# Layer-normalised gated graph recurrence, then graph attention, with residual additions

A Trainium2 kernel in raw Bass, and a series of changes to it. Each change is traced through the code, then its result is given.

The kernel handles graphs in pairs of groups, four graphs to a group, and runs the first pair, a loop on each engine over the middle pairs, and the last pair with a schedule of its own that ends in `TAIL`. A setup block first transposes and multiplies the weights on the tensor engine, passing each result through a rotating list of PSUM banks, `banks`; the scalar engine then copies out a high part and the vector engine a low part, except that for `col` each copies one half. In the main block the tensor engine forms gate sums, transposes, scores and attention products, the scalar engine applies the nonlinear functions, the vector engine does the elementwise state and softmax work, GpSimd computes the normalisation factors, and the sync engine loads and stores. Every engine has its own instruction stream, and only semaphores order them; the awaited counts come from `per_group`, `per_chunk`, `per_gate` and similar functions of the pair p, group a and chunk or half.

## The inputs

The reference program's inputs, by name, type and shape:

~~~text
x: float32 [128, 128, 256]
adj: int32 [128, 128, 128]
L0_gnn_weight: float32 [3, 256, 256]
L0_gnn_w_ih: float32 [768, 256]
L0_gnn_w_hh: float32 [768, 256]
L0_gnn_b_ih: float32 [768]
L0_gnn_b_hh: float32 [768]
L1_gnn_W: float32 [256, 256]
L1_gnn_a: float32 [1, 512]
~~~

## The kernel

This version passes the check below. Parts that the changes do not touch are left out, as marked.

~~~python
from contextlib import ExitStack
import concourse.bass as bass
from concourse import mybir
F32 = mybir.dt.float32
F32R = mybir.dt.float32r
F16 = mybir.dt.float16
I32 = mybir.dt.int32
ALU = mybir.AluOpType
ACT = mybir.ActivationFunctionType
AX_X = mybir.AxisListType.X
P = 128
D = 256
KC = D // P
GROUP = 4
T = GROUP * P
LAYERS = 3
GATES = 3 * KC
ALPHA = 0.2
EPS = 1e-5
MASKED = -1e30
HSCALE = 2048.0
PSCALE = 16384.0
STEPS = ("hn0", "r0", "in0", "z0", "hn1", "r1", "in1", "z1")
SIDE = {
# ... lines 25 to 66 left out
    (5, 2): [("attend", 1, 0, -1), ("neighbours", 0, 0, 0, 1), ("stats_gnn", 1, 1)],
    (5, 3): [("residual", 0, 1, 0), ("attend", 1, 1, -1)],
    (5, 4): [("first_transpose", 0, 1, 1), ("update", 1, 2, 0, 0)],
    (5, 5): [("neighbours", 0, 0, 1, 1), ("stats_att", 0, 0)],
    (5, 6): [("apply_gnn", 1, 1)],
    (5, 7): [("split_gnn", 1, 1), ("apply_att", 0, 0)],
}
SETUP_SIDE = {
    9: [("stats_gnn", 0)],
    17: [("stats_gnn", 1), ("apply_gnn", 0), ("split_gnn", 0)],
    21: [("first_transpose", 0, 0)],
    22: [("neighbours", 0, 0)],
    23: [("first_transpose", 0, 1)],
    24: [("neighbours", 0, 1)],
}
HEAD = [("apply_gnn", 1), ("split_gnn", 1)]
LAST_SLOT_SIDE = {
    (5, 0): [("residual", 0, 0, 0), ("update", 0, 2, 1, 0)],
    (5, 1): [("gather", 1, 1, -1), ("attend", 1, 0, -1)],
    (5, 2): [("residual", 0, 1, 0), ("stats_att", 0, 0)],
    (5, 3): [("attend", 1, 1, -1)],
    (5, 4): [("update", 1, 2, 0, 0), ("apply_att", 0, 0)],
    (5, 5): [("split_att", 0, 0), ("dots", 0, 0, 0)],
    (5, 6): [("dots", 0, 1, 0)],
    (5, 7): [("scores", 0, 0)],
}
TAIL = [("update", 1, 2, 1), ("residual", 1, 0), ("softmax", 0), ("residual", 1, 1), ("stats_att", 1),
        ("probs_transpose", 0), ("gather", 0, 0), ("gather", 0, 1), ("apply_att", 1), ("attend", 0, 0),
        ("split_att", 1), ("dots", 1, 0), ("dots", 1, 1), ("scores", 1), ("softmax", 1),
        ("attend", 0, 1), ("probs_transpose", 1), ("gather", 1, 0), ("gather", 1, 1), ("attend", 1, 0),
        ("attend", 1, 1)]
def per_group(p, a):
    return p * 2 + a + 1
def per_chunk(p, a, c):
    return p * 4 + 2 * a + c + 1
def per_graph(p, a, b):
    return p * 8 + 4 * a + b + 1
def per_gate(p, a, layer, c):
    return p * 12 + 4 * layer + 2 * a + c + 1
def per_later_layer(p, a, layer, c):
    return p * 8 + 4 * (layer - 1) + 2 * a + c + 1
def per_load(p):
    return p * 16 + 16
def wait_reached(engine, semaphore, count):
    if not (isinstance(count, int) and count < 1):
        engine.wait_ge(semaphore, count)
def graph_blocks(nc, x, adj, weight, w_ih, w_hh, b_ih, b_hh, att_w, att_a, out):
# ... lines 114 to 117 left out
    with ctx:
        def sb(name, shape, dtype):
            return ctx.enter_context(nc.sbuf_tensor(name, shape, dtype))
        def sem(name):
            return ctx.enter_context(nc.semaphore(name))
# ... lines 123 to 135 left out
        quarter, per_d, eps, minus_half = (consts[:, i, :] for i in range(4))
        def both(name, shape, dtype):
            return [sb(f"{name}{a}", shape, dtype) for a in range(2)]
        x_in = both("x_in", [P, GROUP, D], F32)
# ... lines 140 to 149 left out
        def bank(name):
            return ctx.enter_context(nc.psum_tensor(name, [P, 512], F32))
        nb_bank, t_bank = bank("nb_bank"), bank("t_bank")
        KINDS = ("gnn", "att")
# ... lines 154 to 162 left out
        LN_STEPS = 10
# ... lines 164 to 170 left out
        def dram_group(view, index):
            return view[bass.ds(index, 1)].rearrange("n t b d -> (n t) b d")
        def exists(p):
            return not isinstance(p, int) or 0 <= p < pairs
        def load_gnn(sp, p, a):
            index = sp.snap(p * 2 + a)
            wait_reached(sp, relu_gnn_ready, per_group(p - 1, a))
            sp.dma_start(x_in[a][:], dram_group(x_v, index)).then_inc(x_in_loaded[a], 16)
            wait_reached(sp, adj_s_ready, per_group(p - 1, a))
            sp.dma_start(adj_in[a][:], dram_group(adj_v, index)).then_inc(adj_in_loaded[a], 16)
        def statistics(kind, source):
            for b in range(GROUP):
                last = nc.vector.bn_stats(stats[kind][:, b, :], source[:, b, :])
            last.then_inc(stats_ready[kind], 1)
        def stats_gnn(dve, p, a):
            dve.wait_ge(x_in_loaded[a], per_load(p))
            wait_reached(dve, ln_step["gnn"], (per_group(p, a) - 1) * LN_STEPS)
            statistics("gnn", x_in[a])
            dve.wait_ge(adj_in_loaded[a], per_load(p))
            wait_reached(dve, nb_done, per_gate(p - 1, a, 2, 1))
            nc.vector.tensor_scalar(adj_s[a][:], adj_in[a][:], 0.0, 1.0 / HSCALE, ALU.not_equal,
                                    ALU.mult).then_inc(adj_s_ready, 1)
        def split_gnn(dve, p, a):
            dve.wait_ge(first_h_hi_ready, per_group(p, a))
            for c in range(KC):
                last = nc.vector.scalar_tensor_tensor(h_lo[a][:, c], relu_gnn[:, :, c * P:(c + 1) * P], HSCALE,
                                                      h_hi[a][:, c], ALU.mult, ALU.subtract)
            last.then_inc(first_h_lo_ready, 1)
        def norm(kind, source, target, ready):
            rstd, shift = ln[kind][7], ln[kind][9]
            for b in range(GROUP):
                last = nc.scalar.activation(target[:, b, :], source[:, b, :], ACT.Relu,
                                            bias=shift[:, b:b + 1], scale=rstd[:, b:b + 1])
            last.then_inc(ready, 1)
        def apply_gnn(act, p, a):
            wait_reached(act, first_t_done, per_chunk(p, a, 0) - 1)
            wait_reached(act, first_h_lo_ready, per_group(p, a) - 1)
            act.wait_ge(ln_step["gnn"], per_group(p, a) * LN_STEPS)
            norm("gnn", x_in[a], relu_gnn, relu_gnn_ready)
            wait_reached(act, nb_done, per_gate(p - 1, a, 2, 1))
            act.wait_ge(relu_gnn_ready, per_group(p, a))
            for c in range(KC):
                last = nc.scalar.activation(h_hi[a][:, c], relu_gnn[:, :, c * P:(c + 1) * P], ACT.Copy,
                                            scale=HSCALE)
            last.then_inc(first_h_hi_ready, 1)
        def norm_factors(pool, kind, p, a, last_read):
# ... lines 217 to 230 left out
            pool.wait_ge(step, base + 4)
            nc.gpsimd.tensor_tensor(gap2_4, gap2, quarter, ALU.mult).then_inc(step, 1)
            pool.wait_ge(step, base + 6)
            nc.gpsimd.tensor_tensor(var, gap2_4, m2_d, ALU.add).then_inc(step, 1)
# ... lines 235 to 238 left out
            pool.wait_ge(step, base + 9)
            nc.gpsimd.tensor_tensor(shift, scaled, rstd, ALU.mult).then_inc(step, 1)
        def products(bank_ap, terms, start=True, stop=True):
            todo = [m for w_hi, w_lo, d_hi, d_lo in terms for m in ((w_hi, d_hi), (w_hi, d_lo), (w_lo, d_hi))]
            for i, (w, d) in enumerate(todo):
                last = nc.tensor.matmul(bank_ap, w, d, start=start and i == 0,
                                        stop=stop and i == len(todo) - 1)
            return last
        def group_transposes(source, blocks, target=t_bank):
            for b in range(GROUP):
                last = nc.tensor.transpose(target[:, b * P:(b + 1) * P], blocks(source, b), ident[:])
            return last
        def first_transpose_pe(pe, p, a, c):
            pe.wait_ge(relu_gnn_ready, per_group(p, a))
            wait_reached(pe, first_ht_lo_ready, per_chunk(p, a, c) - 1)
            wait_reached(pe, x1_ready, per_chunk(p - 1, a, c))
            group_transposes(relu_gnn, lambda s, b: s[:, b, c * P:(c + 1) * P]).then_inc(first_t_done, 1)
        def neighbours_pe(pe, p, a, layer, c):
# ... lines 257 to 269 left out
        def first_transpose_act(act, p, a, c):
            act.wait_ge(first_t_done, per_chunk(p, a, c))
            nc.scalar.activation(ht[a][:, c, :], t_bank[:], ACT.Copy)
            nc.scalar.activation(ht_hi[0][a][:, c, :], t_bank[:], ACT.Copy).then_inc(first_ht_hi_ready, 1)
        def neighbours_act(act, p, a, layer, c):
            act.wait_ge(nb_done, per_gate(p, a, layer, c))
            nc.scalar.activation(nb_hi[a][:, c, :], nb_bank[:], ACT.Copy).then_inc(nb_hi_ready, 1)
        def low_part(lo, whole, hi, ready):
            nc.vector.tensor_tensor(lo, whole, hi.bitcast(F32), ALU.subtract).then_inc(ready, 1)
        def first_transpose_dve(dve, p, a, c):
            dve.wait_ge(first_ht_hi_ready, per_chunk(p, a, c))
            low_part(ht_lo[0][a][:, c, :], t_bank[:], ht_hi[0][a][:, c, :], first_ht_lo_ready)
        def neighbours_dve(dve, p, a, layer, c):
            dve.wait_ge(nb_hi_ready, per_gate(p, a, layer, c))
            low_part(nb_lo[a][:, c, :], nb_bank[:], nb_hi[a][:, c, :], nb_lo_ready)
        with ExitStack() as setup:
            def tmp(name, shape, dtype=F32):
                return setup.enter_context(nc.sbuf_tensor(name, shape, dtype))
            raw_ih = tmp("raw_ih", [P, GATES, D])
            raw_hh = tmp("raw_hh", [P, GATES, D])
            raw_w = tmp("raw_w", [P, LAYERS, KC, D])
            raw_att = tmp("raw_att", [P, KC, D])
            att_col = tmp("att_col", [P, 2, KC])
            ih_hi = tmp("ih_hi", [P, KC, 3 * D], F32R)
            ih_lo = tmp("ih_lo", [P, KC, 3 * D], F32R)
            w_hi = tmp("w_hi", [P, LAYERS, KC, D], F32R)
            w_lo = tmp("w_lo", [P, LAYERS, KC, D], F32R)
            banks = [setup.enter_context(nc.psum_tensor(f"setup_bank{i}", [P, 512], F32)) for i in range(4)]
            LOADS = ("ih", "w", "hh", "att", "col", "bih", "bhh")
            loaded = {what: setup.enter_context(nc.semaphore(f"{what}_loaded")) for what in LOADS}
            ident_ready = setup.enter_context(nc.semaphore("ident_ready"))
            bank_full = setup.enter_context(nc.semaphore("bank_full"))
            hi_ready = setup.enter_context(nc.semaphore("hi_ready"))
            bank_read = setup.enter_context(nc.semaphore("bank_read"))
            bias_step = setup.enter_context(nc.semaphore("bias_step"))
            COLS = (slice(0, 2 * D), slice(2 * D, 3 * D))
            HALF = (slice(0, 3 * P), slice(3 * P, 6 * P))
            fills = [("ih", k, half) for k in range(KC) for half in range(2)]
            fills += [("w", (layer, k), 0) for layer in range(LAYERS) for k in range(KC)]
            transposed = len(fills)
            fills += [("wi", (0, k), part) for k in range(KC) for part in range(2)]
            fills += [("hh", k, part) for k in range(KC) for part in range(2)]
            fills += [("wi", (1, k), part) for k in range(KC) for part in range(2)]
            fills += [("att", k, 0) for k in range(KC)] + [("col", 0, 0)]
            fills += [("wi", (2, k), part) for k in range(KC) for part in range(2)]
            def setup_order(fill, side):
                for n, (what, where, which) in enumerate(fills):
                    fill(n, what, where, which)
                    for stage, *group in SETUP_SIDE.get(n, ()):
                        if stage in side:
                            side[stage](0, *group)
            def split_target(what, where, which):
                if what == "ih":
                    return ih_hi[:, where, HALF[which]], ih_lo[:, where, HALF[which]], 1.0
                if what == "w":
                    layer, e = where
                    return w_hi[:, layer, e, :], w_lo[:, layer, e, :], 1.0
                if what == "hh":
                    return wh_hi[:, where, COLS[which]], wh_lo[:, where, COLS[which]], (0.5 if which else 1.0)
                if what == "att":
                    return wa_hi[:, where, :], wa_lo[:, where, :], 1.0
                if what == "col":
                    return c12[:, 0, :], c12[:, 1, :], 1.0
                layer, k = where
                return wi_hi[:, layer, k, COLS[which]], wi_lo[:, layer, k, COLS[which]], 1.0
            with nc.Block() as block:
                @block.sync
                def _(sp):
                    sp.dma_start(raw_ih[:], w_ih.rearrange("(c p) e -> p c e", p=P)).then_inc(loaded["ih"], 16)
                    sp.dma_start(raw_w[:], weight.rearrange("l (c p) e -> p l c e", p=P)).then_inc(loaded["w"], 16)
                    load_gnn(sp, 0, 0)
                    sp.dma_start(raw_hh[:], w_hh.rearrange("(c p) e -> p c e", p=P)).then_inc(loaded["hh"], 16)
                    load_gnn(sp, 0, 1)
                    sp.dma_start(raw_att[:], att_w.rearrange("(c p) f -> p c f", p=P)).then_inc(loaded["att"], 16)
                    with nc.allow_non_contiguous_dma(reason="small vectors, once"):
                        sp.dma_start(att_col[:], att_a.rearrange("o (w k p) -> p (o w) k", w=2, p=P)).then_inc(loaded["col"], 16)
                        sp.dma_start(bih[:], b_ih.rearrange("(c p) -> p c", p=P)).then_inc(loaded["bih"], 16)
                        sp.dma_start(bhh[:], b_hh.rearrange("(c p) -> p c", p=P)).then_inc(loaded["bhh"], 16)
                @block.gpsimd
                def _(pool):
                    nc.gpsimd.memset(ident[:], 0.0).then_inc(ident_ready, 1)
                    nc.gpsimd.memset(quarter, 0.25)
                    nc.gpsimd.memset(per_d, 1.0 / D)
                    nc.gpsimd.memset(eps, EPS)
                    nc.gpsimd.memset(minus_half, -0.5).then_inc(ident_ready, 1)
                    pool.wait_ge(ident_ready, 2)
                    nc.gpsimd.affine_select(out=ident[:], in_=ident[:], compare_op=ALU.not_equal, fill=1.0, base=0,
                                            pattern=[[-1, P]], channel_multiplier=1).then_inc(ident_ready, 1)
                    setup_order(lambda *fill: None, {
                        "stats_gnn": lambda p, a: norm_factors(pool, "gnn", p, a, relu_gnn_ready)})
                @block.tensor
                def _(pe):
                    def fill(n, what, where, which):
                        bank = banks[n % 4]
                        if what != "wi":
                            pe.wait_ge(loaded[what], 16)
                        if n >= 4:
                            pe.wait_ge(bank_read, n - 3)
                        if what == "ih":
                            for j in range(3):
                                last = nc.tensor.transpose(bank[:, j * P:(j + 1) * P],
                                                           raw_ih[:, 3 * which + j, where * P:(where + 1) * P], ident[:])
                        elif what == "w":
                            layer, e = where
                            for j in range(KC):
                                last = nc.tensor.transpose(bank[:, j * P:(j + 1) * P],
                                                           raw_w[:, layer, j, e * P:(e + 1) * P], ident[:])
                        elif what == "hh":
                            for j in range(4 if which == 0 else 2):
                                last = nc.tensor.transpose(bank[:, j * P:(j + 1) * P],
                                                           raw_hh[:, 4 * which + j, where * P:(where + 1) * P], ident[:])
                        elif what == "att":
                            for j in range(KC):
                                last = nc.tensor.transpose(bank[:, j * P:(j + 1) * P],
                                                           raw_att[:, j, where * P:(where + 1) * P], ident[:])
                        elif what == "col":
                            for i in range(2):
                                for j in range(KC):
                                    last = nc.tensor.matmul(bank[:, i * D:(i + 1) * D],
                                                            att_col[:, i, j:j + 1].broadcast_to([P, P]),
                                                            raw_att[:, j, :], start=(j == 0), stop=(j == KC - 1))
                        else:
                            layer, k = where
                            cols = COLS[which]
                            pe.wait_ge(bank_read, transposed)
                            last = products(bank[:, 0:cols.stop - cols.start],
                                            [(w_hi[:, layer, e, k * P:(k + 1) * P], w_lo[:, layer, e, k * P:(k + 1) * P],
                                              ih_hi[:, e, cols], ih_lo[:, e, cols]) for e in range(KC)])
                        last.then_inc(bank_full, 1)
                    pe.wait_ge(ident_ready, 3)
                    setup_order(fill, {"first_transpose": lambda *which: first_transpose_pe(pe, *which),
                                       "neighbours": lambda p, a, c: neighbours_pe(pe, p, a, 0, c)})
                @block.scalar
                def _(act):
                    def fill(n, *which):
                        hi, _, scale = split_target(*which)
                        act.wait_ge(bank_full, n + 1)
                        nc.scalar.activation(hi, banks[n % 4][:, 0:hi.shape[-1]], ACT.Copy,
                                             scale=scale).then_inc(hi_ready, 1)
                    setup_order(fill, {"apply_gnn": lambda p, a: apply_gnn(act, p, a),
                                       "first_transpose": lambda *which: first_transpose_act(act, *which),
                                       "neighbours": lambda p, a, c: neighbours_act(act, p, a, 0, c)})
                @block.vector
                def _(dve):
                    def fill(n, *which):
                        hi, lo, scale = split_target(*which)
                        dve.wait_ge(hi_ready, n + 1)
                        if which[0] == "col":
                            nc.vector.tensor_copy(lo, banks[n % 4][:, D:2 * D]).then_inc(bank_read, 1)
                            return
                        nc.vector.scalar_tensor_tensor(lo, banks[n % 4][:, 0:lo.shape[-1]], scale, hi.bitcast(F32),
                                                       ALU.mult, ALU.subtract).then_inc(bank_read, 1)
                    setup_order(fill, {"stats_gnn": lambda p, a: stats_gnn(dve, p, a),
                                       "split_gnn": lambda p, a: split_gnn(dve, p, a),
                                       "first_transpose": lambda *which: first_transpose_dve(dve, *which),
                                       "neighbours": lambda p, a, c: neighbours_dve(dve, p, a, 0, c)})
                    for what in ("bih", "bhh"):
                        dve.wait_ge(loaded[what], 16)
                    nc.vector.tensor_tensor(b_rz[:], bih[:, 0:4], bhh[:, 0:4], ALU.add).then_inc(bias_step, 1)
                    dve.wait_ge(bias_step, 1)
                    nc.vector.tensor_scalar(b_rz[:], b_rz[:], 0.5, None, ALU.mult)
                    nc.vector.tensor_scalar(b_hn[:], bhh[:, 4:6], 0.5, None, ALU.mult)
# ... lines 432 to 450 left out
        pt_lo = sb("pt_lo", [P, GROUP, P], F16)
        row_max = sb("row_max", [P, GROUP], F32)
        minus_max = sb("minus_max", [P, GROUP], F32)
        row_sum = sb("row_sum", [P, GROUP], F32)
        row_inv = sb("row_inv", [P, GROUP], F32)
        hn_bank, r_bank, in_bank, z_bank = bank("hn_bank"), bank("r_bank"), bank("in_bank"), bank("z_bank")
        w_bank, s_bank = bank("w_bank"), bank("s_bank")
        def after_gates(p):
            return isinstance(p, int) and p == pairs - 1
        def gather_bank(p, half):
            return r_bank if after_gates(p) and half == 1 else s_bank
        def attend_bank(p, half):
            return (z_bank, nb_bank)[half] if after_gates(p) else w_bank
        x_res_loaded = [sem(f"x_res_loaded{a}") for a in range(2)]
        adj_att_loaded = [sem(f"adj_att_loaded{a}") for a in range(2)]
        out_stored = [sem(f"out_stored{a}") for a in range(2)]
        hn_done, r_done, in_done, z_done = sem("hn_done"), sem("r_done"), sem("in_done"), sem("z_done")
        t_done, res_t_done = sem("t_done"), sem("res_t_done")
        gather_done, s2_done, probs_t_done, attend_done = (sem("gather_done"), sem("s2_done"), sem("probs_t_done"),
# ... lines 470 to 506 left out
        with nc.Block() as block:
            @block.sync
            def _(sp):
                def store(p, a):
                    index = sp.snap(p * 2 + a)
                    sp.wait_ge(out_ready, per_chunk(p, a, 1))
                    sp.dma_start(dram_group(out_v, index), x_res[a][:]).then_inc(out_stored[a], 16)
                def load_att(p, a):
                    index = sp.snap(p * 2 + a)
                    wait_reached(sp, out_stored[a], per_load(p - 1))
                    sp.dma_start(x_res[a][:], dram_group(x_v, index)).then_inc(x_res_loaded[a], 16)
                    wait_reached(sp, mask_ready, per_group(p - 1, a))
                    sp.dma_start(adj_att[a][:], dram_group(adj_v, index)).then_inc(adj_att_loaded[a], 16)
                def pair(p):
                    for a in range(2):
                        if exists(p + 1):
                            load_gnn(sp, p + 1, a)
                    for a in range(2):
                        if exists(p - 1):
                            store(p - 1, a)
                        load_att(p, a)
                pair(0)
                with sp.Fori(1, pairs - 1) as p:
                    pair(p)
                pair(pairs - 1)
                for a in range(2):
                    store(pairs - 1, a)
                for a in range(2):
                    sp.wait_ge(out_stored[a], per_load(pairs - 1))
            @block.tensor
            def _(pe):
                def gate(p, a, layer, name, c):
# ... lines 539 to 545 left out
                    if name == "hn":
                        if c == 0 and layer == 0:
                            pe.wait_ge(first_ht_lo_ready, per_chunk(p, a, 1))
                        elif c == 0:
                            pe.wait_ge(ht_lo_ready, per_later_layer(p, a, layer, 1))
                        wait_reached(pe, hn_ready, n - 1)
                        products(hn_bank[:], from_h).then_inc(hn_done, 1)
                    elif name == "r":
                        wait_reached(pe, tanh_r_ready, n - 1)
                        products(r_bank[:], from_h, stop=False)
                        if c == 0:
                            pe.wait_ge(nb_lo_ready, per_gate(p, a, layer, 1))
                        products(r_bank[:], from_nb, start=False).then_inc(r_done, 1)
                    elif name == "in":
# ... lines 560 to 564 left out
                def columns_of(source, b):
                    return source[:, b * P:(b + 1) * P]
                def transpose(p, a, layer, c):
                    pe.wait_ge(h_ready, per_gate(p, a, layer - 1, c))
                    wait_reached(pe, h_lo_ready, per_later_layer(p, a, layer, c) - 1)
                    if layer == 1 and a == 0 and c == 0:
                        pe.wait_ge(first_ht_lo_ready, per_chunk(p, 1, 1))
                    group_transposes(ht[a][:, c, :], columns_of).then_inc(t_done, 1)
                def residual(p, a, c):
                    pe.wait_ge(h_ready, per_gate(p, a, LAYERS - 1, c))
                    wait_reached(pe, x1_ready, per_chunk(p, a, c) - 1)
                    if a == 0 and c == 0:
                        pe.wait_ge(h_lo_ready, per_later_layer(p, 1, 2, 1))
                    if exists(p + 1) and (a, c) != (0, 0):
                        before = (0, 0) if a == 0 else ((0, 1) if c == 0 else (1, 0))
                        pe.wait_ge(first_ht_lo_ready, per_chunk(p + 1, *before))
                    group_transposes(ht[a][:, c, :], columns_of).then_inc(res_t_done, 1)
                def scores(p, a):
                    pe.wait_ge(dots_ready, per_group(p, a))
                    wait_reached(pe, vt_lo_ready, per_chunk(p, a, 0) - 1)
                    for b in range(GROUP):
                        last = nc.tensor.transpose(s_bank[:, b * P:(b + 1) * P],
                                                   s12[a][:, b, 1:2].broadcast_to([P, P]), ident[:])
                    last.then_inc(s2_done, 1)
                def probs_transpose(p, a):
                    pe.wait_ge(prob_ready, per_group(p, a))
                    for b in range(GROUP):
                        last = nc.tensor.transpose(s_bank[:, b * P:(b + 1) * P], prob[:, b, :], ident[:])
                    last.then_inc(probs_t_done, 1)
                def gather(p, a, half):
                    n = per_chunk(p, a, half)
                    pe.wait_ge(u_lo_ready, per_group(p, a))
                    pe.wait_ge(pt_lo_ready, per_group(p, a))
                    if after_gates(p) and half == 1:
                        pe.wait_ge(tanh_r_ready, per_gate(p, 1, LAYERS - 1, 1))
                        if a == 1:
                            pe.wait_ge(vt_lo_ready, n - 2)
                    elif half == 1:
                        pe.wait_ge(vt_lo_ready, n - 1)
                    for k in range(KC):
                        for i in range(2):
# ... lines 606 to 610 left out
                    last.then_inc(gather_done, 1)
                def attend(p, a, half):
                    n = per_chunk(p, a, half)
                    pe.wait_ge(vt_lo_ready, n)
                    if after_gates(p) and a == 0:
                        pe.wait_ge(tanh_z_ready, per_gate(p, 1, LAYERS - 1, 1))
                        pe.wait_ge(nb_lo_ready, per_gate(p, 1, LAYERS - 1, 1))
                    else:
                        wait_reached(pe, out_ready, n - 2 if after_gates(p) else n - 1)
                    for i in range(2):
                        nodes = slice((2 * half + i) * P, (2 * half + i + 1) * P)
# ... lines 622 to 629 left out
            def _(act):
                def gate(p, a, layer, name, c):
                    n = per_gate(p, a, layer, c)
                    if name == "hn":
                        act.wait_ge(hn_done, n)
                        wait_reached(act, rn_ready, n - 2)
                        nc.scalar.activation(hn_b[c][:], hn_bank[:], ACT.Identity,
                                             bias=b_hn[:, c:c + 1]).then_inc(hn_ready, 1)
                    elif name == "r":
                        act.wait_ge(r_done, n)
                        wait_reached(act, rn_ready, n - 2)
                        nc.scalar.activation(tanh_r[c][:], r_bank[:], ACT.Tanh, bias=b_rz[:, c:c + 1],
                                             scale=0.5).then_inc(tanh_r_ready, 1)
                    elif name == "z":
                        act.wait_ge(n_pre_ready, n)
                        wait_reached(act, h_ready, n - 2)
                        nc.scalar.activation(n_out[c][:], n_pre[c][:], ACT.Tanh,
                                             bias=bih[:, 4 + c:5 + c]).then_inc(n_ready, 1)
                        act.wait_ge(z_done, n)
                        wait_reached(act, zdiff_ready, n - 2)
                        nc.scalar.activation(tanh_z[c][:], z_bank[:], ACT.Tanh, bias=b_rz[:, 2 + c:3 + c],
                                             scale=0.5).then_inc(tanh_z_ready, 1)
                def split_state(p, a, layer, c):
                    act.wait_ge(h_ready, per_gate(p, a, layer - 1, c))
                    nc.scalar.activation(ht_hi[layer % 2][a][:, c, :], ht[a][:, c, :],
                                         ACT.Copy).then_inc(ht_hi_ready, 1)
                def apply_att(p, a):
                    wait_reached(act, u_lo_ready, per_group(p, a) - 1)
                    wait_reached(act, dots_ready, per_group(p, a) - 1)
                    act.wait_ge(ln_step["att"], per_group(p, a) * LN_STEPS)
                    norm("att", x_res[a], relu_att, relu_att_ready)
                def split_att(p, a):
                    wait_reached(act, gather_done, per_chunk(p, 0, 0) - 1)
                    act.wait_ge(relu_att_ready, per_group(p, a))
                    nc.scalar.activation(u_hi[a][:], relu_att[:], ACT.Copy, scale=HSCALE).then_inc(u_hi_ready, 1)
                def transpose(p, a, layer, c):
                    act.wait_ge(t_done, per_later_layer(p, a, layer, c))
                    nc.scalar.activation(h_hi[a][:, c].rearrange("p b t -> p (b t)"), t_bank[:], ACT.Copy,
                                         scale=HSCALE).then_inc(h_hi_ready, 1)
                def softmax(p, a):
                    act.wait_ge(minus_max_ready, per_group(p, a))
                    wait_reached(act, probs_t_done, per_group(p, a) - 1)
                    for b in range(GROUP):
                        last = nc.scalar.activation(prob[:, b, :], score[:, b, :], ACT.Exp,
                                                    bias=minus_max[:, b:b + 1], accum_out=row_sum[:, b:b + 1])
                    last.then_inc(prob_ready, 1)
                def probs_transpose(p, a):
                    act.wait_ge(probs_t_done, per_group(p, a))
                    wait_reached(act, gather_done, per_chunk(p, a, 0) - 1)
                    nc.scalar.activation(pt_hi[:].rearrange("p b t -> p (b t)"), s_bank[:], ACT.Copy,
                                         scale=PSCALE).then_inc(pt_hi_ready, 1)
                def gather(p, a, half):
                    act.wait_ge(gather_done, per_chunk(p, a, half))
                    wait_reached(act, attend_done, per_chunk(p, a, 0) - 1)
                    nc.scalar.activation(vt_hi[:, :, 2 * P * half:2 * P * (half + 1)],
                                         gather_bank(p, half)[:].rearrange("p (k t) -> p k t", k=KC), ACT.Copy,
                                         scale=1.0 / (HSCALE * PSCALE)).then_inc(vt_hi_ready, 1)
# ... lines 687 to 693 left out
            def _(dve):
                def gate(p, a, layer, name, c):
                    n = per_gate(p, a, layer, c)
                    if name == "r":
                        dve.wait_ge(hn_ready, n)
                        dve.wait_ge(tanh_r_ready, n)
                        wait_reached(dve, n_ready, n - 2)
                        nc.vector.scalar_tensor_tensor(n_pre[c][:], tanh_r[c][:], 1.0, hn_b[c][:], ALU.add,
                                                       ALU.mult).then_inc(rn_ready, 1)
                    elif name == "in":
                        dve.wait_ge(rn_ready, n)
                        dve.wait_ge(in_done, n)
                        nc.vector.tensor_tensor(n_pre[c][:], n_pre[c][:], in_bank[:], ALU.add).then_inc(n_pre_ready, 1)
                def update(p, a, layer, c):
                    n = per_gate(p, a, layer, c)
                    dve.wait_ge(n_ready, n)
                    wait_reached(dve, h_ready, n - 2)
                    nc.vector.tensor_tensor(diff[c][:], ht[a][:, c, :], n_out[c][:], ALU.subtract).then_inc(diff_ready, 1)
                    dve.wait_ge(diff_ready, n)
                    dve.wait_ge(tanh_z_ready, n)
                    nc.vector.scalar_tensor_tensor(diff[c][:], tanh_z[c][:], 1.0, diff[c][:], ALU.add,
                                                   ALU.mult).then_inc(zdiff_ready, 1)
                    dve.wait_ge(zdiff_ready, n)
                    nc.vector.scalar_tensor_tensor(ht[a][:, c, :], diff[c][:], 0.5, n_out[c][:], ALU.mult,
                                                   ALU.add).then_inc(h_ready, 1)
                def split_state(p, a, layer, c):
                    q = layer % 2
                    dve.wait_ge(ht_hi_ready, per_later_layer(p, a, layer, c))
                    low_part(ht_lo[q][a][:, c, :], ht[a][:, c, :], ht_hi[q][a][:, c, :], ht_lo_ready)
                def stats_att(p, a):
                    dve.wait_ge(x1_ready, per_chunk(p, a, 1))
                    wait_reached(dve, ln_step["att"], (per_group(p, a) - 1) * LN_STEPS)
                    statistics("att", x_res[a])
                def transpose(p, a, layer, c):
                    dve.wait_ge(h_hi_ready, per_later_layer(p, a, layer, c))
                    nc.vector.scalar_tensor_tensor(h_lo[a][:, c].rearrange("p b t -> p (b t)"), t_bank[:], HSCALE,
                                                   h_hi[a][:, c].rearrange("p b t -> p (b t)"), ALU.mult,
                                                   ALU.subtract).then_inc(h_lo_ready, 1)
                def residual(p, a, c):
                    dve.wait_ge(x_res_loaded[a], per_load(p))
                    dve.wait_ge(res_t_done, per_chunk(p, a, c))
                    part = x_res[a][:, :, c * P:(c + 1) * P]
                    nc.vector.tensor_tensor(part, part, t_bank[:].rearrange("p (b t) -> p b t", b=GROUP),
                                            ALU.add).then_inc(x1_ready, 1)
                def split_att(p, a):
                    dve.wait_ge(u_hi_ready, per_group(p, a))
                    wait_reached(dve, gather_done, per_chunk(p, 0, 0) - 1)
                    nc.vector.scalar_tensor_tensor(u_lo[a][:], relu_att[:], HSCALE, u_hi[a][:], ALU.mult,
                                                   ALU.subtract).then_inc(u_lo_ready, 1)
                def dots(p, a, half):
                    for b in (2 * half, 2 * half + 1):
                        for i in range(2):
# ... lines 746 to 749 left out
                        last.then_inc(dots_ready, 1)
                def scores(p, a):
                    n = per_group(p, a)
                    dve.wait_ge(adj_att_loaded[a], per_load(p))
                    wait_reached(dve, probs_t_done, n - 1)
                    nc.vector.tensor_scalar(prob[:], adj_att[a][:], 0.0, MASKED, ALU.is_equal,
                                            ALU.mult).then_inc(mask_ready, 1)
                    dve.wait_ge(s2_done, n)
                    wait_reached(dve, prob_ready, n - 1)
                    nc.vector.tensor_tensor(score[:], s_bank[:].rearrange("p (b t) -> p b t", b=GROUP),
                                            s12[a][:, :, 0:1].broadcast_to([P, GROUP, P]),
                                            ALU.add).then_inc(sum_ready, 1)
                    dve.wait_ge(sum_ready, n)
                    nc.vector.scalar_tensor_tensor(score[:], score[:], ALPHA, score[:], ALU.mult,
                                                   ALU.max).then_inc(leaky_ready, 1)
                    dve.wait_ge(leaky_ready, n)
                    dve.wait_ge(mask_ready, n)
                    nc.vector.tensor_tensor(score[:], score[:], prob[:], ALU.add).then_inc(masked_ready, 1)
                    dve.wait_ge(masked_ready, n)
                    nc.vector.tensor_reduce(row_max[:], score[:], AX_X, ALU.max).then_inc(max_ready, 1)
                    dve.wait_ge(max_ready, n)
                    nc.vector.tensor_scalar(minus_max[:], row_max[:], -1.0, None, ALU.mult).then_inc(minus_max_ready, 1)
                def probs_transpose(p, a):
                    n = per_group(p, a)
                    dve.wait_ge(prob_ready, n)
                    nc.vector.reciprocal(row_inv[:], row_sum[:]).then_inc(inv_ready, 1)
                    dve.wait_ge(inv_ready, n)
                    nc.vector.scalar_tensor_tensor(row_scale[a][:], row_max[:], 0.5 * MASKED, row_inv[:], ALU.is_gt,
                                                   ALU.mult).then_inc(row_scale_ready, 1)
                    dve.wait_ge(pt_hi_ready, n)
                    nc.vector.scalar_tensor_tensor(pt_lo[:].rearrange("p b t -> p (b t)"), s_bank[:], PSCALE,
                                                   pt_hi[:].rearrange("p b t -> p (b t)"), ALU.mult,
                                                   ALU.subtract).then_inc(pt_lo_ready, 1)
                def gather(p, a, half):
                    dve.wait_ge(vt_hi_ready, per_chunk(p, a, half))
                    part = slice(2 * P * half, 2 * P * (half + 1))
                    nc.vector.scalar_tensor_tensor(vt_lo[:, :, part],
                                                   gather_bank(p, half)[:].rearrange("p (k t) -> p k t", k=KC),
                                                   1.0 / (HSCALE * PSCALE), vt_hi[:, :, part].bitcast(F32),
                                                   ALU.mult, ALU.subtract).then_inc(vt_lo_ready, 1)
                def attend(p, a, half):
                    dve.wait_ge(attend_done, per_chunk(p, a, half))
                    dve.wait_ge(row_scale_ready, per_group(p, a))
                    for i in range(2):
# ... lines 794 to 807 left out
            def _(pool):
                all_pairs(pool, lambda *step: None, {
                    "stats_gnn": lambda p, a: norm_factors(pool, "gnn", p, a, relu_gnn_ready),
                    "stats_att": lambda p, a: norm_factors(pool, "att", p, a, relu_att_ready)})
_INS = ["x", "adj", "L0_gnn_weight", "L0_gnn_w_ih", "L0_gnn_w_hh", "L0_gnn_b_ih", "L0_gnn_b_hh", "L1_gnn_W",
        "L1_gnn_a"]
def kernel(**inputs):
# ... lines 815 to 820 left out
    for name in _INS:
        a = _np.ascontiguousarray(inputs[name])
        arrays[f"in_{name}_dram"] = a
        args.append(nc.dram_tensor(f"in_{name}_dram", a.shape, _mybir.dt.from_np(a.dtype), kind="ExternalInput").ap())
    out = nc.dram_tensor("out_dram", inputs["x"].shape, _mybir.dt.float32, kind="ExternalOutput").ap()
# ... lines 826 to 829 left out
~~~

## The check

Each version is built for the chip and then run in the instruction-level simulator with its race detector on. The run must end, and the outputs must be finite and agree with the reference within bounds. A version can fail by a data race (a PSUM bank conflict among them), a semaphore race, a deadlock, NaN or inf, wrong values, a read of memory that it has not written, or a refusal by the build. The simulator fills memory that was never written with NaN and refuses most reads of bytes that still belong to an earlier tile.

## Change 1, to the kernel above

~~~diff
--- before.py
+++ after.py
@@ -88,13 +88,12 @@
     (5, 4): [("update", 1, 2, 0, 0), ("apply_att", 0, 0)],
     (5, 5): [("split_att", 0, 0), ("dots", 0, 0, 0)],
     (5, 6): [("dots", 0, 1, 0)],
-    (5, 7): [("scores", 0, 0)],
 }
-TAIL = [("update", 1, 2, 1), ("residual", 1, 0), ("softmax", 0), ("residual", 1, 1), ("stats_att", 1),
-        ("probs_transpose", 0), ("gather", 0, 0), ("gather", 0, 1), ("apply_att", 1), ("attend", 0, 0),
-        ("split_att", 1), ("dots", 1, 0), ("dots", 1, 1), ("scores", 1), ("softmax", 1),
-        ("attend", 0, 1), ("probs_transpose", 1), ("gather", 1, 0), ("gather", 1, 1), ("attend", 1, 0),
-        ("attend", 1, 1)]
+TAIL = [("update", 1, 2, 1), ("residual", 1, 0), ("residual", 1, 1), ("stats_att", 1), ("scores", 0),
+        ("apply_att", 1), ("split_att", 1), ("softmax", 0), ("dots", 1, 0), ("dots", 1, 1),
+        ("probs_transpose", 0), ("scores", 1), ("gather", 0, 0), ("gather", 0, 1), ("softmax", 1),
+        ("attend", 0, 0), ("attend", 0, 1), ("probs_transpose", 1), ("gather", 1, 0), ("gather", 1, 1),
+        ("attend", 1, 0), ("attend", 1, 1)]
 def per_group(p, a):
     return p * 2 + a + 1
 def per_chunk(p, a, c):
@@ -295,7 +294,7 @@
             w_hi = tmp("w_hi", [P, LAYERS, KC, D], F32R)
             w_lo = tmp("w_lo", [P, LAYERS, KC, D], F32R)
             banks = [setup.enter_context(nc.psum_tensor(f"setup_bank{i}", [P, 512], F32)) for i in range(4)]
-            LOADS = ("ih", "w", "hh", "att", "col", "bih", "bhh")
+            LOADS = ("ih", "ih_tail", "w", "hh", "att", "col", "bih", "bhh")
             loaded = {what: setup.enter_context(nc.semaphore(f"{what}_loaded")) for what in LOADS}
             ident_ready = setup.enter_context(nc.semaphore("ident_ready"))
             bank_full = setup.enter_context(nc.semaphore("bank_full"))
@@ -304,7 +303,7 @@
             bias_step = setup.enter_context(nc.semaphore("bias_step"))
             COLS = (slice(0, 2 * D), slice(2 * D, 3 * D))
             HALF = (slice(0, 3 * P), slice(3 * P, 6 * P))
-            fills = [("ih", k, half) for k in range(KC) for half in range(2)]
+            fills = [("ih", k, half) for half in range(2) for k in range(KC)]
             fills += [("w", (layer, k), 0) for layer in range(LAYERS) for k in range(KC)]
             transposed = len(fills)
             fills += [("wi", (0, k), part) for k in range(KC) for part in range(2)]
@@ -335,7 +334,10 @@
             with nc.Block() as block:
                 @block.sync
                 def _(sp):
-                    sp.dma_start(raw_ih[:], w_ih.rearrange("(c p) e -> p c e", p=P)).then_inc(loaded["ih"], 16)
+                    ih_v = w_ih.rearrange("(c p) e -> p c e", p=P)
+                    for half in range(2):
+                        sp.dma_start(raw_ih[:, 3 * half:3 * half + 3], ih_v[:, 3 * half:3 * half + 3]).then_inc(
+                            loaded["ih_tail" if half else "ih"], 16)
                     sp.dma_start(raw_w[:], weight.rearrange("l (c p) e -> p l c e", p=P)).then_inc(loaded["w"], 16)
                     load_gnn(sp, 0, 0)
                     sp.dma_start(raw_hh[:], w_hh.rearrange("(c p) e -> p c e", p=P)).then_inc(loaded["hh"], 16)
@@ -362,7 +364,7 @@
                     def fill(n, what, where, which):
                         bank = banks[n % 4]
                         if what != "wi":
-                            pe.wait_ge(loaded[what], 16)
+                            pe.wait_ge(loaded["ih_tail" if what == "ih" and which else what], 16)
                         if n >= 4:
                             pe.wait_ge(bank_read, n - 3)
                         if what == "ih":
@@ -457,6 +459,8 @@
         w_bank, s_bank = bank("w_bank"), bank("s_bank")
         def after_gates(p):
             return isinstance(p, int) and p == pairs - 1
+        def scores_bank(p, a):
+            return hn_bank if after_gates(p) and a == 1 else s_bank
         def gather_bank(p, half):
             return r_bank if after_gates(p) and half == 1 else s_bank
         def attend_bank(p, half):
@@ -581,9 +585,12 @@
                     group_transposes(ht[a][:, c, :], columns_of).then_inc(res_t_done, 1)
                 def scores(p, a):
                     pe.wait_ge(dots_ready, per_group(p, a))
-                    wait_reached(pe, vt_lo_ready, per_chunk(p, a, 0) - 1)
+                    if after_gates(p) and a == 1:
+                        pe.wait_ge(hn_ready, per_gate(p, 1, LAYERS - 1, 1))
+                    else:
+                        wait_reached(pe, vt_lo_ready, per_chunk(p, a, 0) - 1)
                     for b in range(GROUP):
-                        last = nc.tensor.transpose(s_bank[:, b * P:(b + 1) * P],
+                        last = nc.tensor.transpose(scores_bank(p, a)[:, b * P:(b + 1) * P],
                                                    s12[a][:, b, 1:2].broadcast_to([P, P]), ident[:])
                     last.then_inc(s2_done, 1)
                 def probs_transpose(p, a):
@@ -756,7 +763,7 @@
                                             ALU.mult).then_inc(mask_ready, 1)
                     dve.wait_ge(s2_done, n)
                     wait_reached(dve, prob_ready, n - 1)
-                    nc.vector.tensor_tensor(score[:], s_bank[:].rearrange("p (b t) -> p b t", b=GROUP),
+                    nc.vector.tensor_tensor(score[:], scores_bank(p, a)[:].rearrange("p (b t) -> p b t", b=GROUP),
                                             s12[a][:, :, 0:1].broadcast_to([P, GROUP, P]),
                                             ALU.add).then_inc(sum_ready, 1)
                     dve.wait_ge(sum_ready, n)
~~~

The change reorders `TAIL`, moves `scores` for group 0 there, gives the last pair's group-1 scores `hn_bank`, and loads and transposes `raw_ih` in two halves. Two things are to be checked: whether `probs_transpose` for group 1 overwrites `s_bank` only after group 0's `gather` result is read out, and whether the `hn_ready` wait covers the last gate read of `hn_bank`.

In the last pair `gather_bank` sends half 0 of each group to `s_bank` and half 1 to `r_bank`. For half 0 of group 0 the scalar engine reads `s_bank` into `vt_hi`. The vector engine waits for that on `vt_hi_ready`, reads the bank into `vt_lo`, and raises `vt_lo_ready` to 4p + 1. `("attend", 0, 0)` stands before `("probs_transpose", 1)` in `TAIL`, and its tensor side has `pe.wait_ge(vt_lo_ready, n)` with n = 4p + 1. The Trainium skill's TensorE page states that matmuls start and complete in program order, so group 1's transposes write `s_bank` after both reads.

The scalar engine's "hn" gate step reads `hn_bank` and adds 1 to `hn_ready`: 3 layers, 2 groups and 2 chunks make 12 per pair. `per_gate(p, 1, LAYERS - 1, 1)` is 12p + 8 + 2 + 1 + 1 = 12p + 12, the count of the final read. Both `scores` functions take the bank from `scores_bank(p, a)`.

In setup, rows 0 to 2 of `raw_ih` go with `loaded["ih"]` and rows 3 to 5 with `loaded["ih_tail"]`, as each fill waits.

Verdict: it passes the check.

Result: the version passed the check.

## Change 2, on top of change 1

~~~diff
--- before.py
+++ after.py
@@ -73,11 +73,13 @@
 }
 SETUP_SIDE = {
     9: [("stats_gnn", 0)],
-    17: [("stats_gnn", 1), ("apply_gnn", 0), ("split_gnn", 0)],
-    21: [("first_transpose", 0, 0)],
-    22: [("neighbours", 0, 0)],
-    23: [("first_transpose", 0, 1)],
-    24: [("neighbours", 0, 1)],
+    13: [("apply_gnn", 0)],
+    17: [("split_gnn", 0)],
+    19: [("stats_gnn", 1)],
+    22: [("first_transpose", 0, 0)],
+    23: [("neighbours", 0, 0)],
+    25: [("first_transpose", 0, 1)],
+    27: [("neighbours", 0, 1)],
 }
 HEAD = [("apply_gnn", 1), ("split_gnn", 1)]
 LAST_SLOT_SIDE = {
@@ -86,13 +88,12 @@
     (5, 2): [("residual", 0, 1, 0), ("stats_att", 0, 0)],
     (5, 3): [("attend", 1, 1, -1)],
     (5, 4): [("update", 1, 2, 0, 0), ("apply_att", 0, 0)],
-    (5, 5): [("split_att", 0, 0), ("dots", 0, 0, 0)],
-    (5, 6): [("dots", 0, 1, 0)],
+    (5, 5): [("split_att", 0, 0)],
 }
-TAIL = [("update", 1, 2, 1), ("residual", 1, 0), ("residual", 1, 1), ("stats_att", 1), ("scores", 0),
-        ("apply_att", 1), ("split_att", 1), ("softmax", 0), ("dots", 1, 0), ("dots", 1, 1),
+TAIL = [("update", 1, 2, 1), ("residual", 1, 0), ("residual", 1, 1), ("stats_att", 1), ("dots", 0, 0),
+        ("dots", 0, 1), ("scores", 0), ("apply_att", 1), ("split_att", 1), ("softmax", 0), ("dots", 1, 0), ("dots", 1, 1),
         ("probs_transpose", 0), ("scores", 1), ("gather", 0, 0), ("gather", 0, 1), ("softmax", 1),
-        ("attend", 0, 0), ("attend", 0, 1), ("probs_transpose", 1), ("gather", 1, 0), ("gather", 1, 1),
+        ("attend", 0, 0), ("probs_transpose", 1), ("attend", 0, 1), ("gather", 1, 0), ("gather", 1, 1),
         ("attend", 1, 0), ("attend", 1, 1)]
 def per_group(p, a):
     return p * 2 + a + 1
@@ -293,7 +294,7 @@
             ih_lo = tmp("ih_lo", [P, KC, 3 * D], F32R)
             w_hi = tmp("w_hi", [P, LAYERS, KC, D], F32R)
             w_lo = tmp("w_lo", [P, LAYERS, KC, D], F32R)
-            banks = [setup.enter_context(nc.psum_tensor(f"setup_bank{i}", [P, 512], F32)) for i in range(4)]
+            banks = [setup.enter_context(nc.psum_tensor(f"setup_bank{i}", [P, 512], F32)) for i in range(6)]
             LOADS = ("ih", "ih_tail", "w", "hh", "att", "col", "bih", "bhh")
             loaded = {what: setup.enter_context(nc.semaphore(f"{what}_loaded")) for what in LOADS}
             ident_ready = setup.enter_context(nc.semaphore("ident_ready"))
@@ -307,10 +308,10 @@
             fills += [("w", (layer, k), 0) for layer in range(LAYERS) for k in range(KC)]
             transposed = len(fills)
             fills += [("wi", (0, k), part) for k in range(KC) for part in range(2)]
+            fills += [("wi", (1, k), part) for k in range(KC) for part in range(2)]
             fills += [("hh", k, part) for k in range(KC) for part in range(2)]
-            fills += [("wi", (1, k), part) for k in range(KC) for part in range(2)]
+            fills += [("wi", (2, k), part) for k in range(KC) for part in range(2)]
             fills += [("att", k, 0) for k in range(KC)] + [("col", 0, 0)]
-            fills += [("wi", (2, k), part) for k in range(KC) for part in range(2)]
             def setup_order(fill, side):
                 for n, (what, where, which) in enumerate(fills):
                     fill(n, what, where, which)
@@ -362,11 +363,11 @@
                 @block.tensor
                 def _(pe):
                     def fill(n, what, where, which):
-                        bank = banks[n % 4]
+                        bank = banks[n % len(banks)]
                         if what != "wi":
                             pe.wait_ge(loaded["ih_tail" if what == "ih" and which else what], 16)
-                        if n >= 4:
-                            pe.wait_ge(bank_read, n - 3)
+                        if n >= len(banks):
+                            pe.wait_ge(bank_read, n + 1 - len(banks))
                         if what == "ih":
                             for j in range(3):
                                 last = nc.tensor.transpose(bank[:, j * P:(j + 1) * P],
@@ -406,7 +407,7 @@
                     def fill(n, *which):
                         hi, _, scale = split_target(*which)
                         act.wait_ge(bank_full, n + 1)
-                        nc.scalar.activation(hi, banks[n % 4][:, 0:hi.shape[-1]], ACT.Copy,
+                        nc.scalar.activation(hi, banks[n % len(banks)][:, 0:hi.shape[-1]], ACT.Copy,
                                              scale=scale).then_inc(hi_ready, 1)
                     setup_order(fill, {"apply_gnn": lambda p, a: apply_gnn(act, p, a),
                                        "first_transpose": lambda *which: first_transpose_act(act, *which),
~~~

The change uses six setup banks, reorders the setup fills and their side work, and moves `dots` for group 0 into the tail schedule and a `probs_transpose` within it. Two things are to be checked: whether the tensor, scalar and vector `fill` functions address the same entry of `banks` for every `n`, and whether `s_bank` is fully read before `probs_transpose` for group 1 writes it between the two `attend` steps.

`fills` holds `ih` at 0 to 3, `w` at 4 to 9, and `("wi", (0, 0), 0)` at 10. The tensor and scalar engines use `banks[n % len(banks)]`, which is n % 6, while the vector engine's `fill` still has `banks[n % 4]`. They part at fill 4: the result lies in `banks[4]` and the vector engine reads `banks[0]`. Fills 4 to 9 read 256 columns of entries where an `ih` fill wrote 3 × 128 = 384, so those reads take another fill's data, with no wait between those of fills 4 to 7 and the tensor engine's fills 6 to 9 there, but every column that they read has been written.

Fill 10 is a `COLS[0]` part of 512 columns, written to `banks[4]`. The vector engine reads 512 columns of `banks[10 % 4]`, entry 2. That entry got columns 0 to 383 from fill 2 and 0 to 255 from fill 8. The next fill placed there is 14, and the vector engine waits only for `hi_ready` at 11. Nothing that this read waits for has written columns 384 to 511, so it reads them unwritten.

The `s_bank` place is in order: `attend` for (0, 0) waits for `vt_lo_ready` at 4p + 1, after both reads of half 0, and half 1 is in `r_bank`.

Verdict: it reads memory that it has not written, or goes out of bounds.

Result: the version read memory that it had not written, or went out of bounds.

~~~text
RuntimeError: Attempt to read data for psum tensor setup_bank2 (id: 5) accessed memory that's partially uninitialized
~~~

## Change 3, on top of change 1

~~~diff
--- before.py
+++ after.py
@@ -303,7 +303,7 @@
             bias_step = setup.enter_context(nc.semaphore("bias_step"))
             COLS = (slice(0, 2 * D), slice(2 * D, 3 * D))
             HALF = (slice(0, 3 * P), slice(3 * P, 6 * P))
-            fills = [("ih", k, half) for half in range(2) for k in range(KC)]
+            fills = [("ih", k, half) for k in range(KC) for half in range(2)]
             fills += [("w", (layer, k), 0) for layer in range(LAYERS) for k in range(KC)]
             transposed = len(fills)
             fills += [("wi", (0, k), part) for k in range(KC) for part in range(2)]
@@ -334,10 +334,7 @@
             with nc.Block() as block:
                 @block.sync
                 def _(sp):
-                    ih_v = w_ih.rearrange("(c p) e -> p c e", p=P)
-                    for half in range(2):
-                        sp.dma_start(raw_ih[:, 3 * half:3 * half + 3], ih_v[:, 3 * half:3 * half + 3]).then_inc(
-                            loaded["ih_tail" if half else "ih"], 16)
+                    sp.dma_start(raw_ih[:], w_ih.rearrange("(c p) e -> p c e", p=P)).then_inc(loaded["ih"], 16)
                     sp.dma_start(raw_w[:], weight.rearrange("l (c p) e -> p l c e", p=P)).then_inc(loaded["w"], 16)
                     load_gnn(sp, 0, 0)
                     sp.dma_start(raw_hh[:], w_hh.rearrange("(c p) e -> p c e", p=P)).then_inc(loaded["hh"], 16)
~~~

The change loads `raw_ih` with a single DMA again and restores the earlier order of the `ih` fills, leaving the tensor engine's `fill` as it is. Two things are to be checked: whether all engines take the `ih` fills in one order with matching targets, and whether every semaphore that the tensor engine's `fill` waits on for `ih` receives its increment of 16.

`setup_order` walks one list for every engine, now (k 0, half 0), (k 0, half 1), (k 1, half 0), (k 1, half 1). The tensor engine transposes rows `3 * which + j` for three values of j, and `split_target` sends the result to `HALF[which]`, 384 columns, for the scalar and vector engines alike. The order and the targets agree.

The single DMA ends in `.then_inc(loaded["ih"], 16)`. `LOADS` still creates `ih_tail`, and the tensor engine's `fill` still chooses `"ih_tail" if what == "ih" and which else what`. With the diff applied, no line increments `loaded["ih_tail"]`; it stays at 0.

Fill 0 waits on `loaded["ih"]` and completes, so `bank_full` is 1. Fill 1 has `which` = 1 and waits for `loaded["ih_tail"]` to reach 16, so the tensor engine stops there. The scalar engine's fill 1 needs `bank_full` at 2, so `hi_ready` stays at 1. The vector engine's fill 1 needs `hi_ready` at 2. No engine can advance the count that the tensor engine awaits, and the setup block never ends.

Verdict: it deadlocks.

Result: the version deadlocked.

~~~text
DeadlockException: Deadlock detected!
simulate(): machine quiescent with 58 timeline(s) still parked — deadlock:
  core 0 I-121: parked on DeviceAcquire { device: Engine { engine: PE, component: WAIT_STAGE }, role: OTHER, parts: DeviceParts { mask: 65535, mode: 0 } }
  core 0 I-121: parked on SemWait { wait: SyncWait { sync_type: semaphore, id: 121, ant_name: Some("ih_tail_loaded"), wait_mode: sem_ge_imm, wait_value: Some(16), wait_reg: None }, receive_overhead_ns: 29 }
  core 0 I-122: parked on DeviceAcquire { device: Engine { engine: PE, component: WAIT_STAGE }, role: OTHER, parts: DeviceParts { mask: 65535, mode: 0 } }
  core 0 I-123: parked on DeviceAcquire { device: Engine { engine: PE, component: WAIT_STAGE }, role: OTHER, parts: DeviceParts { mask: 65535, mode: 0 } }
[cut]
~~~
